# A change to a kernel

A Trainium2 kernel in raw Bass. Each change is traced through the code before it is run; then its result is given, and at the end why.

## The inputs

The reference program's inputs, by name, type and shape:

~~~text
L0_attn_a_x: float32 [8, 1024, 128]
L0_attn_a_Wqkv: float32 [384, 128]
L0_attn_a_bqkv: float32 [384]
L0_attn_a_gq: float32 [128]
L0_attn_a_gk: float32 [128]
L0_attn_a_Wout: float32 [128, 128]
L0_attn_a_bout: float32 [128]
L0_attn_a_gout: float32 [128]
L0_attn_b_time_decay: float32 [128]
L0_attn_b_time_first: float32 [128]
L0_attn_b_time_mix_k: float32 [1, 1, 128]
L0_attn_b_time_mix_v: float32 [1, 1, 128]
L0_attn_b_time_mix_r: float32 [1, 1, 128]
L0_attn_b_Wk: float32 [128, 128]
L0_attn_b_Wv: float32 [128, 128]
L0_attn_b_Wr: float32 [128, 128]
L0_attn_b_Wo: float32 [128, 128]
L0_ffn_Wr: float32 [8, 128]
L0_ffn_br: float32 [8]
L0_ffn_Wl1: float32 [8, 128, 512]
L0_ffn_bl1: float32 [8, 512]
L0_ffn_Wl2: float32 [8, 256, 128]
L0_ffn_bl2: float32 [8, 128]
L0_ffn_biases_N: float32 [8]
~~~

## The kernel

This version passes the check below. Parts that the changes do not touch are left out, as marked.

~~~python
from contextlib import ExitStack
import concourse.bass as bass
from concourse import mybir
F32 = mybir.dt.float32
BF16 = mybir.dt.bfloat16
I32 = mybir.dt.int32
U32 = mybir.dt.uint32
ALU = mybir.AluOpType
ACT = mybir.ActivationFunctionType
AX = mybir.AxisListType
P = 128
BATCH, SEQ, D = 8, 1024, 128
TOKENS = BATCH * SEQ
TPC = 4
CHUNK = TPC * P
HALVES = SEQ // CHUNK
CHUNKS = TOKENS // CHUNK
TILES = TOKENS // P
HEADS, DH = 16, 8
NE, TOPK, HID = 8, 2, 256
HCH = HID // P
REGION = TOKENS + P
STEP = 4
XTILES = -(-(TOKENS * TOPK // P + NE - 1) // STEP) * STEP
LOADED = XTILES + 4
RES_W = D + HEADS
RES_PITCH = 256
LN_EPS, RMS_EPS, LIN_EPS = 1e-5, 1.1920929e-07, 1e-6
NO_PAST = -1e38
B_QKV, B_OUT = 0, 3 * D
B_UP, B_DOWN = B_OUT + D, B_OUT + D + NE * 2 * HID
B_ALL = B_DOWN + NE * D
K_ID, K_TRI, K_BLOCK = 0, P, 2 * P
K_HEAD = 3 * P
K_IOTA = K_HEAD + HEADS
K_REGION = K_IOTA + NE
K_PART = K_REGION + NE
K_TILE = K_PART + 1
K_ALL = K_TILE + LOADED
V_DECAY, V_FIRST, V_MIXK, V_MIXV, V_MIXR = range(5)
def program(nc, x, cosine, sine, consts, w_qkv, w_out, g_qk, g_qk_swapped, g_out, bias_cols, w_router,
            router_rows, w_up, w_down, channel, w_k, w_v, w_r, w_o, out):
    with ExitStack() as ctx:
        def sb(name, shape, dt=F32):
            return ctx.enter_context(nc.sbuf_tensor(name, shape, dt))
        def sem(name):
            return ctx.enter_context(nc.semaphore(name))
        def sem2(name):
            return [sem(f"{name}{c}") for c in range(HALVES)]
        def dram(name, shape, dt=F32):
            return nc.dram_tensor(name, shape, dt).ap()
        x1_dram = dram("x1_dram", [TOKENS, D])
        x3_dram = dram("x3_dram", [TOKENS, D])
        queue_dram = dram("queue_dram", [NE * REGION, D])
        result_dram = dram("result_dram", [XTILES * P, D])
        split_dram = dram("split_dram", [3, B_ALL], BF16)
        k_sb = sb("k_sb", [P, K_ALL])
        wqkv_sb = sb("wqkv_sb", [P, 3 * D])
# ... lines 59 to 66 left out
        expo = sb("expo", [P, 4, CHUNK])
        cos_sb, sin_sb = (expo[:, 2 * i:2 * i + 2, :].rearrange("p a (t d) -> p (a t) d", d=D) for i in range(2))
        ex = sb("ex", [P, 4, CHUNK])
        past, past_j = (ex[0:1, 2 * i:2 * i + 2, :].rearrange("p a n -> p (a n)")[:, 0:(NE - 1) * LOADED].rearrange(
            "p (e t) -> p e t", e=NE - 1) for i in range(2))
        rope_c = sb("rope_c", [P, SEQ // P, 2 * D])
        rope_s = sb("rope_s", [P, SEQ // P, 2 * D])
# ... lines 74 to 87 left out
        wnow_sb = sb("wnow_sb", [P, 3, D])
        wpast_sb = sb("wpast_sb", [P, 3, D])
        wo_sb = sb("wo_sb", [P, D])
        zeros = sb("zeros", [P, D])
        ident = k_sb[:, K_ID:K_ID + P]
        xin = [sb(f"xin{c}", [P, TPC, D]) for c in range(HALVES)]
        xmid = [sb(f"xmid{c}", [P, TPC, D]) for c in range(HALVES)]
        xres = [sb(f"xres{c}", [P, TPC, D]) for c in range(HALVES)]
        hmix = sb("hmix", [P, TPC, D])
        hffn = [sb(f"hffn{c}", [P, TPC, D]) for c in range(HALVES)]
        stats = sb("stats", [P, TPC, 6])
        meanvar = sb("meanvar", [P, TPC, 2])
        deviation = sb("deviation", [P, TPC])
        rstd = sb("rstd", [P, TPC])
# ... lines 102 to 127 left out
        top_f = sb("top_f", [P, TPC, TOPK])
# ... lines 129 to 134 left out
        place_f = sb("place_f", [P, TPC, TOPK])
        place_i = [sb(f"place_i{c}", [P, TPC * TOPK], I32) for c in range(HALVES)]
        score_all = sb("score_all", [P, TILES, NE])
        onehot_all = sb("onehot_all", [P, TILES, TOPK, NE])
        place_all = sb("place_all", [P, TILES, TOPK])
        big = sb("big", [P, TILES, TOPK, NE])
        small_a = sb("small_a", [P, TILES, NE])
        top_all = sb("top_all", [P, TILES])
        gate_w = sb("gate_w", [P, TILES, TOPK])
        gate_sum = sb("gate_sum", [P, TILES])
        gate_all = sb("gate_all", [P, TILES, TOPK])
        back_f = sb("back_f", [P, TILES, TOPK])
        back_all = sb("back_all", [P, TILES, TOPK], I32)
        count = sb("count", [P, NE])
        count_i = sb("count_i", [P, NE], I32)
        ntile_i = sb("ntile_i", [P, NE], I32)
        ntile = sb("ntile", [P, NE])
        cum = sb("cum", [P, NE])
        cum_rows = sb("cum_rows", [P, NE])
        jump = sb("jump", [P, NE])
        shift8 = sb("shift8", [P, NE])
        tail_f = sb("tail_f", [P, NE])
        tail_i = sb("tail_i", [P, NE], I32)
        last_row = sb("last_row", [P, 1])
        expert_f = sb("expert_f", [1, LOADED])
        row_f = sb("row_f", [1, LOADED])
        row_g = sb("row_g", [1, LOADED])
        tile_row = sb("tile_row", [1, LOADED], I32)
        tile_expert = sb("tile_expert", [1, LOADED], I32)
        xtile = [sb(f"xtile{i}", [P, D]) for i in range(4)]
        xtile_t = [sb(f"xtile_t{i}", [P, P]) for i in range(2)]
        silu = [sb(f"silu{i}", [P, HID]) for i in range(2)]
        gated = [sb(f"gated{i}", [P, HID]) for i in range(2)]
        gated_t = [sb(f"gated_t{i}", [P, HID]) for i in range(2)]
        ytile = [sb(f"ytile{i}", [P, D]) for i in range(4)]
        back_i = [sb(f"back_i{c}", [P, TPC * TOPK], I32) for c in range(HALVES)]
        back_x = [sb(f"back_x{c}", [P, TPC * TOPK, D]) for c in range(HALVES)]
        gate = sb("gate", [P, TPC * TOPK])
        hseq = sb("hseq", [P, 1 + SEQ])
# ... lines 174 to 182 left out
        quad = ctx.enter_context(nc.psum_tensor("quad", [P, 4, 512], F32))
        bank = [ctx.enter_context(nc.psum_tensor(f"bank{i}", [P, 512], F32)) for i in range(4, 8)]
        ps_t, ps_vk, ps_out, ps_route = bank
        ps_up = [quad[:, 0, :], quad[:, 1, :]]
        ps_gt = [quad[:, 2, :], quad[:, 3, :]]
        ps_xt = [bank[0], bank[1]]
# ... lines 189 to 194 left out
        ps_out4 = ps_out[:, :].rearrange("p (j n) -> p j n", j=TPC)
        weights_in, rope_in, bias_in, split_out, rows_in = (
            sem("weights_in"), sem("rope_in"), sem("bias_in"), sem("split_out"), sem("rows_in"))
        dve_step, act_step, pool_step = sem("dve_step"), sem("act_step"), sem("pool_step")
        setup_done, split_done, decay_ready = sem("setup_done"), sem("split_done"), sem("decay_ready")
        x_loaded, combined = sem2("x_loaded"), sem("combined")
        x_stored = sem2("x_stored")
# ... lines 202 to 213 left out
        queued = sem2("queued")
        seen_ready, count_ready, tail_ready, tails_queued = (
            sem("seen_ready"), sem("count_ready"), sem("tail_ready"), sem("tails_queued"))
        table_ready, gate_in, gate_exp, back_ready = (
            sem("table_ready"), sem("gate_in"), sem("gate_exp"), sem("back_ready"))
        xtile_in = [sem(f"xtile_in{i}") for i in range(4)]
        xtile_turned, xtilet_ready, up_ready, silu_ready, gated_ready = (
            sem("xtile_turned"), sem("xtilet_ready"), sem("up_ready"), sem("silu_ready"), sem("gated_ready"))
        gated_turned, gatedt_ready, y_ready, ytile_ready = (
            sem("gated_turned"), sem("gatedt_ready"), sem("y_ready"), sem("ytile_ready"))
        y_stored = [sem(f"y_stored{i}") for i in range(4)]
        fetched, place_taken = sem2("fetched"), sem("place_taken")
        kvr_ready, expo_ready, ex_ready, er_ready = sem("kvr_ready"), sem("expo_ready"), sem("ex_ready"), sem("er_ready")
        rwkv_ready, mixed_ready = sem("rwkv_ready"), sem("mixed_ready")
        h3_ready, h3_turned, hseq_ready = sem("h3_ready"), sem("h3_turned"), sem("hseq_ready")
# ... lines 229 to 231 left out
        def rows(dram_ap, chunk):
            return dram_ap[bass.ds(chunk * CHUNK, CHUNK), :].rearrange("(j p) d -> p j d", p=P)
        FIRST, SECOND = 0, 1
        N_TURN, N_UP, N_GATE, N_BACK = XTILES + 3, XTILES + 2, XTILES + 1, XTILES
        SCATTERS = 16 * TPC * TOPK
        WEIGHTS = [(k_sb[:], consts), (wqkv_sb[:], w_qkv), (wout_sb[:], w_out), (wrouter_sb[:], w_router),
# ... lines 238 to 240 left out
        ROPE = [(cos_sb, cosine), (sin_sb, sine), (gqk_sb[:], g_qk), (gqks_sb[:], g_qk_swapped)]
        @block.sync
        def _(sp):
# ... lines 244 to 253 left out
            sp.wait_ge(split_out, 3 * 16)
            sp.wait_ge(setup_done, 1)
            sp.dma_start(bias_rows[0:3, :], split_dram).then_inc(rows_in, 16)
            def residual(b, src, dst, used, done, last):
                for c in range(HALVES):
                    if not last:
                        sp.wait_ge(used, b * HALVES + (done + c + 1))
                        sp.dma_start(xin[c][:], rows(src, b * HALVES + (HALVES + c))).then_inc(x_loaded[c], 16)
                    sp.wait_ge(xres_ready, b * HALVES + (dst[1] + c + 1))
                    sp.dma_start(rows(dst[0], b * HALVES + c), xres[c][:]).then_inc(x_stored[c], 16)
            def experts(f):
                for c in range(HALVES):
                    sp.wait_ge(queued[c], 16 + SCATTERS * BATCH * (f + 1))
                sp.wait_ge(tails_queued, 16 * NE * (f + 1))
                sp.wait_ge(table_ready, f + 1)
                def load(t, i):
                    row = sp.value_load(tile_row[0:1, bass.ds(t, 1)], min_val=0, max_val=NE * REGION - P)
                    sp.dma_start(xtile[i][:], queue_dram[bass.ds(row, P), :]).then_inc(xtile_in[i], 16)
                for t in range(STEP):
                    load(t, t)
                with sp.Fori(0, XTILES // STEP) as n:
                    for i in range(STEP):
                        sp.wait_ge(xtile_turned, n * STEP + (i + 1 + f * N_TURN))
                        load(n * STEP + (i + STEP), i)
                        sp.wait_ge(ytile_ready, n * STEP + (i + 1 + f * N_BACK))
                        sp.dma_start(result_dram[bass.ds(n * (STEP * P) + i * P, P), :], ytile[i][:]).then_inc(y_stored[i], 16)
                sp.wait_ge(xtile_in[STEP - 1], 16 * (LOADED // STEP) * (f + 1))
            with sp.Fori(0, BATCH - 1) as b:
                residual(b, x, (x1_dram, 0), xres_ready, 0, False)
            residual(BATCH - 1, x, (x1_dram, 0), xres_ready, 0, True)
# ... lines 284 to 294 left out
            def final(b, last):
                for c in range(HALVES):
                    sp.wait_ge(combined, b * HALVES + (CHUNKS + c + 1))
                    sp.dma_start(rows(out, b * HALVES + c), xmid[c][:]).then_inc(out_stored[c], 16)
                    if not last:
                        sp.dma_start(xin[c][:], rows(x3_dram, b * HALVES + (HALVES + c))).then_inc(x_loaded[c], 16)
            with sp.Fori(0, BATCH - 1) as b:
                final(b, False)
            final(BATCH - 1, True)
            for c in range(HALVES):
                sp.wait_ge(out_stored[c], 16 * (BATCH + 1))
        @block.gpsimd
        def _(pool):
            def scatter(b, c, f):
                pool.wait_ge(place_ready, b * HALVES + (c + 1 + f * CHUNKS))
                pool.sem_inc(place_taken, 1)
                for j in range(TPC):
                    for k in range(TOPK):
                        m = j * TOPK + k
                        nc.gpsimd.indirect_dma_start(
                            queue_dram, bass.IndirectOffsetOnAxis(ap=place_i[c][:, m:m + 1], axis=0),
                            hffn[c][:, j, :], None).then_inc(queued[c], 16)
            def tails(f):
                pool.wait_ge(tail_ready, f + 1)
                for e in range(NE):
                    nc.gpsimd.indirect_dma_start(
                        queue_dram, bass.IndirectOffsetOnAxis(ap=tail_i[:, e:e + 1], axis=0),
                        zeros[:], None).then_inc(tails_queued, 16)
            def fetch(b, c, f, first=False):
                n = b * HALVES + c
                pool.sem_clear(pool_step)
                if not first:
                    pool.wait_ge(combined, b * HALVES + (c - HALVES + 1 + f * CHUNKS))
                    pool.sem_inc(place_taken, 1)
                nc.gpsimd.tensor_copy(back_i[c][:].rearrange("p (j k) -> p j k", k=TOPK),
                                      back_all[:, bass.ds(n * TPC, TPC), :]).then_inc(pool_step, 1)
                pool.wait_ge(pool_step, 1)
                for m in range(TPC * TOPK):
                    nc.gpsimd.indirect_dma_start(
                        back_x[c][:, m, :], None, result_dram,
                        bass.IndirectOffsetOnAxis(ap=back_i[c][:, m:m + 1], axis=0)).then_inc(fetched[c], 16)
            def results(f):
                pool.wait_ge(back_ready, f + 1)
                for i in range(STEP):
                    pool.wait_ge(y_stored[i], 16 * (N_BACK // STEP * (f + 1) + 1))
                for c in range(HALVES):
                    fetch(0, c, f, first=True)
            pool.wait_ge(setup_done, 1)
            for c in range(HALVES):
                pool.dma_start(queue_dram[bass.ds((c + 1) * REGION - 1, 1), :], zeros[0:1, :]).then_inc(queued[c], 16)
            with pool.Fori(0, BATCH) as b:
                for c in range(HALVES):
                    scatter(b, c, FIRST)
            tails(FIRST)
            results(FIRST)
            with pool.Fori(0, BATCH - 1) as b:
                for c in range(HALVES):
                    fetch(b + 1, c, FIRST)
                    scatter(b, c, SECOND)
            for c in range(HALVES):
                scatter(BATCH - 1, c, SECOND)
            tails(SECOND)
            results(SECOND)
            with pool.Fori(1, BATCH) as b:
                for c in range(HALVES):
                    fetch(b, c, SECOND)
        @block.scalar
        def _(act):
            step = [0]
            def begin():
                act.sem_clear(act_step)
                step[0] = 0
            def settle(ins):
                step[0] += 1
                ins.then_inc(act_step, 1)
                act.wait_ge(act_step, step[0])
# ... lines 371 to 402 left out
            def route(n1):
                deviations(var2_ready, dev2_ready, n1)
                turned(h2_turned, hffn_t[:], h2t_ready, n1)
            def plan(f):
                act.wait_ge(gate_in, f + 1)
                nc.scalar.activation(small_a[:], small_a[:], ACT.Exp).then_inc(gate_exp, 1)
            def experts(f):
                T, U, G, B = f * N_TURN, f * N_UP, f * N_GATE, f * N_BACK
                def turn_x(i, n1):
                    act.wait_ge(xtile_turned, n1)
                    nc.scalar.activation(xtile_t[i][:], ps_xt[i][:, 0:P], ACT.Copy).then_inc(xtilet_ready, 1)
# ... lines 414 to 434 left out
                nc.scalar.activation(e_r, ps_r, ACT.Exp, scale=-1.0).then_inc(er_ready, 1)
                act.wait_ge(expo_ready, n1)
                nc.scalar.activation(ex[:], expo[:], ACT.Exp).then_inc(ex_ready, 1)
            for i in range(STEP):
                act.sem_inc(y_stored[i], 16)
            with act.Fori(0, BATCH) as b:
                begin()
                for c in range(HALVES):
# ... lines 443 to 455 left out
        def _(pe):
            def turn(src):
                for j in range(TPC):
                    last = nc.tensor.transpose(ps_t[:, j * P:(j + 1) * P], src[:, j, :], ident)
                return last
            def bias(dst, column, width, stop):
                return nc.tensor.matmul(dst, ones_bf[:], bias_rows[:, bass.ds(column, width)], start=False, stop=stop)
# ... lines 463 to 515 left out
            def plan(f):
                pe.wait_ge(seen_ready, (f + 1) * CHUNKS)
                nc.tensor.matmul(ps_count, ones_bf[:], seen[:], start=True, stop=True).then_inc(count_ready, 1)
            def experts(f):
                T, G, B = f * N_TURN, f * N_GATE, f * N_BACK
                loads = f * (LOADED // STEP)
                def expert(t):
                    return pe.value_load(tile_expert[0:1, bass.ds(t, 1)], min_val=0, max_val=NE - 1)
                def turn_x(i, nload):
                    pe.wait_ge(xtile_in[i], nload)
                    nc.tensor.transpose(ps_xt[i % 2][:, 0:P], xtile[i][:], ident).then_inc(xtile_turned, 1)
                def up(i, t, n1):
                    e = expert(t)
                    pe.wait_ge(xtilet_ready, n1)
                    nc.tensor.matmul(ps_up[i], xtile_t[i][:], wup_sb[:, bass.ds(e * (2 * HID), 2 * HID)], start=True, stop=False)
                    bias(ps_up[i], e * (2 * HID) + B_UP, 2 * HID, True).then_inc(up_ready, 1)
                def turn_gated(i, n1):
                    pe.wait_ge(gated_ready, n1)
                    for h in range(HCH):
                        last = nc.tensor.transpose(ps_gt[i][:, h * P:(h + 1) * P], gated[i][:, h * P:(h + 1) * P], ident)
                    last.then_inc(gated_turned, 1)
                def down(i, t, n1):
                    e = expert(t)
                    pe.wait_ge(gatedt_ready, n1)
                    for h in range(HCH):
                        nc.tensor.matmul(ps_y[i][:, 0:D], gated_t[i][:, h * P:(h + 1) * P],
                                         wdown_sb[:, bass.ds(e * (HCH * D) + h * D, D)], start=(h == 0), stop=False)
                    bias(ps_y[i][:, 0:D], e * D + B_DOWN, D, True).then_inc(y_ready, 1)
                pe.wait_ge(table_ready, f + 1)
                for t in range(2):
                    turn_x(t, 16 * (1 + loads))
                up(0, 0, 1 + T)
                turn_x(2, 16 * (1 + loads))
                up(1, 1, 2 + T)
                turn_gated(0, 1 + G)
                with pe.Fori(0, XTILES // STEP) as n:
                    for i in range(STEP):
                        turn_x((i + 3) % STEP, (n + ((i + 3) // STEP + 1 + loads)) * 16)
                        up(i % 2, n * STEP + (i + 2), n * STEP + (i + 3 + T))
                        turn_gated((i + 1) % 2, n * STEP + (i + 2 + G))
                        down(i % 2, n * STEP + i, n * STEP + (i + 1 + B))
            def mixing(b, c):
                n1 = b * HALVES + (c + 1)
                pe.wait_ge(h3_ready, n1)
# ... lines 560 to 587 left out
        def _(dve):
            step = [0]
            def begin():
                dve.sem_clear(dve_step)
                step[0] = 0
            def settle(ins):
                step[0] += 1
                ins.then_inc(dve_step, 1)
                dve.wait_ge(dve_step, step[0])
# ... lines 597 to 604 left out
            nc.vector.memset(ones8[:], 1.0)
            nc.vector.memset(ln_eps[:], LN_EPS)
            nc.vector.memset(rms_eps[:], RMS_EPS)
            nc.vector.memset(zeros[:], 0.0)
            nc.vector.memset(hseq[:, 0:1], 0.0)
            nc.vector.memset(top[:, 0:1], NO_PAST)
            nc.vector.memset(num[:, 0:1], 0.0)
            nc.vector.memset(den[:, 0:1], 0.0)
            for c in range(HALVES):
                nc.vector.memset(vpad[c][:], 1.0)
            dve.wait_ge(weights_in, 16 * len(WEIGHTS))
            nc.vector.tensor_copy(tri_bf[:], k_sb[:, K_TRI:K_TRI + P]).then_inc(setup_done, 1)
            dve.wait_ge(rope_in, 16 * len(ROPE))
            for half in range(2):
                cols = slice(half * D, (half + 1) * D)
# ... lines 620 to 628 left out
            def layernorm(src, dst, var, dev, normed, n1):
# ... lines 630 to 635 left out
                dve.wait_ge(dev, n1)
                settle(nc.vector.reciprocal(rstd[:], deviation[:]))
                for j in range(TPC):
                    last = nc.vector.tensor_scalar(dst[:, j, :], src[:, j, :], meanvar[:, j, 0:1], rstd[:, j:j + 1],
                                                   ALU.subtract, ALU.mult)
                last.then_inc(normed, 1)
            def route(b, c, n1, chunk, f):
# ... lines 643 to 645 left out
                settle(nc.vector.tensor_tensor(score[:], ps_score, rows_sb[:, None, 0:NE].to_broadcast([P, TPC, NE]), ALU.add))
                settle(nc.vector.tensor_tensor(biased[:], score[:], rows_sb[:, None, NE:2 * NE].to_broadcast([P, TPC, NE]), ALU.add))
                nc.vector.tensor_copy(score_all[:, bass.ds(chunk * TPC, TPC), :], score[:])
                for j in range(TPC):
                    last = nc.vector.max(top8[:, j, :], biased[:, j, :])
                settle(last)
                for j in range(TPC):
                    last = nc.vector.max_index(top_at[:, j, :], top8[:, j, :], biased[:, j, :])
                settle(last)
                settle(nc.vector.tensor_copy(top_f[:], top_at[:, :, 0:TOPK]))
                settle(nc.vector.tensor_tensor(
                    onehot[:], top_f[:, :, :, None].to_broadcast([P, TPC, TOPK, NE]),
                    k_sb[:, None, None, K_IOTA:K_IOTA + NE].to_broadcast([P, TPC, TOPK, NE]), ALU.is_equal))
                nc.vector.tensor_tensor(member[:], onehot[:, :, 0, :], onehot[:, :, 1, :], ALU.add).then_inc(member_ready, 1)
# ... lines 660 to 664 left out
                settle(nc.vector.tensor_tensor(picked[:], onehot[:], place8[:, :, None, :].to_broadcast([P, TPC, TOPK, NE]), ALU.mult))
                settle(nc.vector.tensor_reduce(place_f[:], picked[:], AX.X, ALU.add))
                nc.vector.tensor_copy(place_i[c][:], place_f[:].rearrange("p j k -> p (j k)")).then_inc(place_ready, 1)
                nc.vector.tensor_copy(place_all[:, bass.ds(chunk * TPC, TPC), :], place_f[:])
            def plan(f):
                begin()
                dve.wait_ge(count_ready, f + 1)
# ... lines 672 to 679 left out
                settle(nc.vector.tensor_tensor_scan(cum[:], ones8[:], ntile[:], 0.0, ALU.mult, ALU.add))
                nc.vector.tensor_scalar(cum_rows[:], cum[:], float(P), None, ALU.mult)
                nc.vector.tensor_scalar(jump[:], ntile[:], -float(P), float(REGION), ALU.mult, ALU.add)
                nc.vector.tensor_scalar(last_row[:], count[:, NE - 1:NE], float((NE - 1) * REGION), None, ALU.add)
                settle(nc.vector.tensor_tensor(shift8[:], cum[:], ntile[:], ALU.subtract))
                settle(nc.vector.scalar_tensor_tensor(shift8[:], shift8[:], float(P), k_sb[:, K_REGION:K_REGION + NE], ALU.mult, ALU.subtract))
                tile_at = k_sb[0:1, K_TILE:K_TILE + LOADED]
                shape = [1, NE - 1, LOADED]
                settle(nc.vector.tensor_tensor(past, tile_at[:, None, :].to_broadcast(shape),
                                               cum_rows[0:1, 0:NE - 1, None].to_broadcast(shape), ALU.is_ge))
                settle(nc.vector.tensor_tensor(past_j, past, jump[0:1, 0:NE - 1, None].to_broadcast(shape), ALU.mult))
                nc.vector.tensor_reduce(expert_f[:], past.rearrange("p e t -> p t e"), AX.X, ALU.add)
                settle(nc.vector.tensor_reduce(row_f[:], past_j.rearrange("p e t -> p t e"), AX.X, ALU.add))
                nc.vector.tensor_copy(tile_expert[:], expert_f[:])
                settle(nc.vector.tensor_tensor(row_g[:], row_f[:], tile_at, ALU.add))
                nc.vector.tensor_scalar(tile_row[:], row_g[:], last_row[0:1, :], None, ALU.min).then_inc(table_ready, 1)
                settle(nc.vector.tensor_tensor(big[:], onehot_all[:], shift8[:, None, None, :].to_broadcast([P, TILES, TOPK, NE]), ALU.mult))
                settle(nc.vector.tensor_reduce(back_f[:], big[:], AX.X, ALU.add))
                nc.vector.tensor_tensor(back_all[:], back_f[:], place_all[:], ALU.add).then_inc(back_ready, 1)
                settle(nc.vector.tensor_reduce(top_all[:], score_all[:], AX.X, ALU.max))
                nc.vector.tensor_tensor(small_a[:], score_all[:], top_all[:, :, None].to_broadcast([P, TILES, NE]), ALU.subtract).then_inc(gate_in, 1)
                dve.wait_ge(gate_exp, f + 1)
# ... lines 702 to 705 left out
                settle(nc.vector.tensor_tensor(gate_all[:], gate_w[:], gate_sum[:, :, None].to_broadcast([P, TILES, TOPK]), ALU.mult))
            def experts(f):
                U, G = f * N_UP, f * N_GATE
                def gate_up(i, n1):
                    dve.wait_ge(silu_ready, n1)
                    nc.vector.tensor_tensor(gated[i][:], silu[i][:], ps_up[i][:, HID:2 * HID], ALU.mult).then_inc(gated_ready, 1)
                def turn(i, n1):
                    dve.wait_ge(gated_turned, n1)
                    nc.vector.tensor_copy(gated_t[i][:], ps_gt[i][:, 0:HID]).then_inc(gatedt_ready, 1)
                gate_up(0, 1 + U)
                with dve.Fori(0, XTILES // STEP) as n:
                    for i in range(STEP):
                        turn(i % 2, n * STEP + (i + 1 + G))
                        gate_up((i + 1) % 2, n * STEP + (i + 2 + U))
            def combine(b, c, f):
                n = b * HALVES + c
                settle(nc.vector.tensor_copy(gate[:].rearrange("p (j k) -> p j k", k=TOPK), gate_all[:, bass.ds(n * TPC, TPC), :]))
                dve.wait_ge(x_loaded[c], (b + (1 + (f + 1) * BATCH)) * 16)
                dve.wait_ge(fetched[c], (b + (1 + f * BATCH)) * SCATTERS)
                if f == SECOND:
                    dve.wait_ge(out_stored[c], (b + 1) * 16)
                for k in range(TOPK):
# ... lines 728 to 833 left out
def kernel(**inputs):
# ... lines 835 to 837 left out
    def wide(v):
        return np.ascontiguousarray(np.broadcast_to(v.reshape(1, -1), (P, v.size)))
    def dense(a):
        return np.ascontiguousarray(a)
# ... lines 842 to 847 left out
    by_feature = lambda t: dense(np.tile(np.repeat(t, 2, axis=1), (1, HEADS)).reshape(SEQ // P, P, D).transpose(1, 0, 2))
    sign = np.tile(np.array([-1.0, 1.0], np.float32), D // 2)
    cosine = by_feature(np.cos(angle).astype(np.float32))
    sine = dense(by_feature(np.sin(angle).astype(np.float32)) * sign)
    consts = np.zeros((P, K_ALL), np.float32)
    part, feature = np.arange(P), np.arange(D)
# ... lines 854 to 858 left out
    consts[:, K_REGION:K_REGION + NE] = np.arange(NE) * REGION
    consts[:, K_PART] = part
    consts[:, K_TILE:K_TILE + LOADED] = np.arange(LOADED) * P
    swap = lambda g: g.reshape(-1, 2)[:, ::-1].reshape(-1)
    biases = np.concatenate([at("bqkv"), at("bout"), ff("bl1").reshape(-1), ff("bl2").reshape(-1)])
    arrays = {
        "x": dense(at("x").reshape(TOKENS, D)),
# ... lines 866 to 878 left out
    args = {name: nc.dram_tensor(name, v.shape, mybir.dt.from_np(v.dtype), kind="ExternalInput").ap()
            for name, v in arrays.items()}
    out = nc.dram_tensor("out", (TOKENS, D), F32, kind="ExternalOutput").ap()
# ... lines 882 to 885 left out
~~~

## The check

Each version is built for the chip and then run in the instruction-level simulator with its race detector on. The run must end, and the outputs must be finite and agree with the reference within bounds. A version can fail by a data race, a semaphore race, a deadlock, NaN or inf, wrong values, a read of memory that it has not written, or a refusal by the build. The simulator fills memory that was never written with NaN and refuses most reads of bytes that still belong to an earlier tile. The race detector takes semaphore waits and drains, with what follows from them, as order. Queue order serves between TensorE's matmuls and transposes, except in the row-tile case below; on another engine it does not order a compute instruction's write after an earlier compute instruction's read, whatever the distance. It also counts as data races, when nothing orders them, two engines on one PSUM bank and 32-partition quadrant, reads included; two matmuls from different row tiles of one tiling mode into one bank and quadrant; and two Pool instructions in which different Q7 cores both read or both write the same 16 partitions, the cores being counted from each operand's start partition. A wait on an engine's compute instruction covers its earlier compute instructions. Most reads of SBUF or PSUM bytes last written under another tensor's name are refused, padding included.

## Change 1, to the kernel above

~~~diff
--- before.py
+++ after.py
@@ -19,10 +19,12 @@
 HEADS, DH = 16, 8
 NE, TOPK, HID = 8, 2, 256
 HCH = HID // P
+ROW_W = D + 2
+NO_RESULT = TOKENS * TOPK
 REGION = TOKENS + P
-STEP = 4
+STEP = 8
 XTILES = -(-(TOKENS * TOPK // P + NE - 1) // STEP) * STEP
-LOADED = XTILES + 4
+LOADED = XTILES + STEP
 RES_W = D + HEADS
 RES_PITCH = 256
 LN_EPS, RMS_EPS, LIN_EPS = 1e-5, 1.1920929e-07, 1e-6
@@ -36,7 +38,8 @@
 K_REGION = K_IOTA + NE
 K_PART = K_REGION + NE
 K_TILE = K_PART + 1
-K_ALL = K_TILE + LOADED
+K_TOKEN = K_TILE + LOADED
+K_ALL = K_TOKEN + TILES
 V_DECAY, V_FIRST, V_MIXK, V_MIXV, V_MIXR = range(5)
 def program(nc, x, cosine, sine, consts, w_qkv, w_out, g_qk, g_qk_swapped, g_out, bias_cols, w_router,
             router_rows, w_up, w_down, channel, w_k, w_v, w_r, w_o, out):
@@ -51,8 +54,8 @@
             return nc.dram_tensor(name, shape, dt).ap()
         x1_dram = dram("x1_dram", [TOKENS, D])
         x3_dram = dram("x3_dram", [TOKENS, D])
-        queue_dram = dram("queue_dram", [NE * REGION, D])
-        result_dram = dram("result_dram", [XTILES * P, D])
+        queue_dram = dram("queue_dram", [NE * REGION, ROW_W])
+        result_dram = dram("result_dram", [NO_RESULT + P + STEP, D])
         split_dram = dram("split_dram", [3, B_ALL], BF16)
         k_sb = sb("k_sb", [P, K_ALL])
         wqkv_sb = sb("wqkv_sb", [P, 3 * D])
@@ -67,7 +70,7 @@
         expo = sb("expo", [P, 4, CHUNK])
         cos_sb, sin_sb = (expo[:, 2 * i:2 * i + 2, :].rearrange("p a (t d) -> p (a t) d", d=D) for i in range(2))
         ex = sb("ex", [P, 4, CHUNK])
-        past, past_j = (ex[0:1, 2 * i:2 * i + 2, :].rearrange("p a n -> p (a n)")[:, 0:(NE - 1) * LOADED].rearrange(
+        past, past_j = (ex[:, 2 * i:2 * i + 2, :].rearrange("p a n -> p (a n)")[:, 0:(NE - 1) * LOADED].rearrange(
             "p (e t) -> p e t", e=NE - 1) for i in range(2))
         rope_c = sb("rope_c", [P, SEQ // P, 2 * D])
         rope_s = sb("rope_s", [P, SEQ // P, 2 * D])
@@ -88,13 +91,13 @@
         wnow_sb = sb("wnow_sb", [P, 3, D])
         wpast_sb = sb("wpast_sb", [P, 3, D])
         wo_sb = sb("wo_sb", [P, D])
-        zeros = sb("zeros", [P, D])
+        tail_rows = sb("tail_rows", [P, ROW_W])
         ident = k_sb[:, K_ID:K_ID + P]
         xin = [sb(f"xin{c}", [P, TPC, D]) for c in range(HALVES)]
         xmid = [sb(f"xmid{c}", [P, TPC, D]) for c in range(HALVES)]
         xres = [sb(f"xres{c}", [P, TPC, D]) for c in range(HALVES)]
         hmix = sb("hmix", [P, TPC, D])
-        hffn = [sb(f"hffn{c}", [P, TPC, D]) for c in range(HALVES)]
+        hffn = [sb(f"hffn{c}", [P, TPC, ROW_W]) for c in range(HALVES)]
         stats = sb("stats", [P, TPC, 6])
         meanvar = sb("meanvar", [P, TPC, 2])
         deviation = sb("deviation", [P, TPC])
@@ -136,15 +139,12 @@
         place_i = [sb(f"place_i{c}", [P, TPC * TOPK], I32) for c in range(HALVES)]
         score_all = sb("score_all", [P, TILES, NE])
         onehot_all = sb("onehot_all", [P, TILES, TOPK, NE])
-        place_all = sb("place_all", [P, TILES, TOPK])
         big = sb("big", [P, TILES, TOPK, NE])
         small_a = sb("small_a", [P, TILES, NE])
         top_all = sb("top_all", [P, TILES])
         gate_w = sb("gate_w", [P, TILES, TOPK])
         gate_sum = sb("gate_sum", [P, TILES])
         gate_all = sb("gate_all", [P, TILES, TOPK])
-        back_f = sb("back_f", [P, TILES, TOPK])
-        back_all = sb("back_all", [P, TILES, TOPK], I32)
         count = sb("count", [P, NE])
         count_i = sb("count_i", [P, NE], I32)
         ntile_i = sb("ntile_i", [P, NE], I32)
@@ -152,22 +152,21 @@
         cum = sb("cum", [P, NE])
         cum_rows = sb("cum_rows", [P, NE])
         jump = sb("jump", [P, NE])
-        shift8 = sb("shift8", [P, NE])
         tail_f = sb("tail_f", [P, NE])
         tail_i = sb("tail_i", [P, NE], I32)
         last_row = sb("last_row", [P, 1])
-        expert_f = sb("expert_f", [1, LOADED])
+        expert_all = sb("expert_all", [P, LOADED])
         row_f = sb("row_f", [1, LOADED])
         row_g = sb("row_g", [1, LOADED])
         tile_row = sb("tile_row", [1, LOADED], I32)
         tile_expert = sb("tile_expert", [1, LOADED], I32)
-        xtile = [sb(f"xtile{i}", [P, D]) for i in range(4)]
+        xtile = [sb(f"xtile{i}", [P, ROW_W]) for i in range(STEP)]
+        result_row = [sb(f"result_row{i}", [P, 1], I32) for i in range(STEP)]
         xtile_t = [sb(f"xtile_t{i}", [P, P]) for i in range(2)]
         silu = [sb(f"silu{i}", [P, HID]) for i in range(2)]
         gated = [sb(f"gated{i}", [P, HID]) for i in range(2)]
         gated_t = [sb(f"gated_t{i}", [P, HID]) for i in range(2)]
-        ytile = [sb(f"ytile{i}", [P, D]) for i in range(4)]
-        back_i = [sb(f"back_i{c}", [P, TPC * TOPK], I32) for c in range(HALVES)]
+        ytile = [sb(f"ytile{i}", [P, D]) for i in range(STEP)]
         back_x = [sb(f"back_x{c}", [P, TPC * TOPK, D]) for c in range(HALVES)]
         gate = sb("gate", [P, TPC * TOPK])
         hseq = sb("hseq", [P, 1 + SEQ])
@@ -195,7 +194,7 @@
         ps_out4 = ps_out[:, :].rearrange("p (j n) -> p j n", j=TPC)
         weights_in, rope_in, bias_in, split_out, rows_in = (
             sem("weights_in"), sem("rope_in"), sem("bias_in"), sem("split_out"), sem("rows_in"))
-        dve_step, act_step, pool_step = sem("dve_step"), sem("act_step"), sem("pool_step")
+        dve_step, act_step = sem("dve_step"), sem("act_step")
         setup_done, split_done, decay_ready = sem("setup_done"), sem("split_done"), sem("decay_ready")
         x_loaded, combined = sem2("x_loaded"), sem("combined")
         x_stored = sem2("x_stored")
@@ -214,15 +213,14 @@
         queued = sem2("queued")
         seen_ready, count_ready, tail_ready, tails_queued = (
             sem("seen_ready"), sem("count_ready"), sem("tail_ready"), sem("tails_queued"))
-        table_ready, gate_in, gate_exp, back_ready = (
-            sem("table_ready"), sem("gate_in"), sem("gate_exp"), sem("back_ready"))
-        xtile_in = [sem(f"xtile_in{i}") for i in range(4)]
+        table_ready, gate_in, gate_exp = sem("table_ready"), sem("gate_in"), sem("gate_exp")
+        xtile_in = [sem(f"xtile_in{i}") for i in range(STEP)]
         xtile_turned, xtilet_ready, up_ready, silu_ready, gated_ready = (
             sem("xtile_turned"), sem("xtilet_ready"), sem("up_ready"), sem("silu_ready"), sem("gated_ready"))
         gated_turned, gatedt_ready, y_ready, ytile_ready = (
             sem("gated_turned"), sem("gatedt_ready"), sem("y_ready"), sem("ytile_ready"))
-        y_stored = [sem(f"y_stored{i}") for i in range(4)]
-        fetched, place_taken = sem2("fetched"), sem("place_taken")
+        y_stored = [sem(f"y_stored{i}") for i in range(STEP)]
+        results_in, place_taken = sem2("results_in"), sem("place_taken")
         kvr_ready, expo_ready, ex_ready, er_ready = sem("kvr_ready"), sem("expo_ready"), sem("ex_ready"), sem("er_ready")
         rwkv_ready, mixed_ready = sem("rwkv_ready"), sem("mixed_ready")
         h3_ready, h3_turned, hseq_ready = sem("h3_ready"), sem("h3_turned"), sem("hseq_ready")
@@ -254,11 +252,17 @@
             sp.wait_ge(split_out, 3 * 16)
             sp.wait_ge(setup_done, 1)
             sp.dma_start(bias_rows[0:3, :], split_dram).then_inc(rows_in, 16)
+            def load_results(chunk, c):
+                rows_of = result_dram[bass.ds(chunk * (CHUNK * TOPK), CHUNK * TOPK), :]
+                sp.dma_start(back_x[c][:].rearrange("p (j k) d -> p j k d", k=TOPK),
+                             rows_of.rearrange("(j p k) d -> p j k d", p=P, k=TOPK)).then_inc(results_in[c], 16)
             def residual(b, src, dst, used, done, last):
                 for c in range(HALVES):
                     if not last:
                         sp.wait_ge(used, b * HALVES + (done + c + 1))
                         sp.dma_start(xin[c][:], rows(src, b * HALVES + (HALVES + c))).then_inc(x_loaded[c], 16)
+                        if src is x1_dram:
+                            load_results(b * HALVES + (HALVES + c), c)
                     sp.wait_ge(xres_ready, b * HALVES + (dst[1] + c + 1))
                     sp.dma_start(rows(dst[0], b * HALVES + c), xres[c][:]).then_inc(x_stored[c], 16)
             def experts(f):
@@ -273,11 +277,13 @@
                     load(t, t)
                 with sp.Fori(0, XTILES // STEP) as n:
                     for i in range(STEP):
-                        sp.wait_ge(xtile_turned, n * STEP + (i + 1 + f * N_TURN))
+                        sp.wait_ge(gated_ready, n * STEP + (i + 1 + f * N_GATE))
                         load(n * STEP + (i + STEP), i)
-                        sp.wait_ge(ytile_ready, n * STEP + (i + 1 + f * N_BACK))
-                        sp.dma_start(result_dram[bass.ds(n * (STEP * P) + i * P, P), :], ytile[i][:]).then_inc(y_stored[i], 16)
-                sp.wait_ge(xtile_in[STEP - 1], 16 * (LOADED // STEP) * (f + 1))
+                for i in range(STEP):
+                    sp.wait_ge(xtile_in[i], 16 * (LOADED // STEP) * (f + 1))
+                    sp.wait_ge(y_stored[i], 16 * (N_BACK // STEP * (f + 1) + 1))
+                for c in range(HALVES):
+                    load_results(c, c)
             with sp.Fori(0, BATCH - 1) as b:
                 residual(b, x, (x1_dram, 0), xres_ready, 0, False)
             residual(BATCH - 1, x, (x1_dram, 0), xres_ready, 0, True)
@@ -298,6 +304,7 @@
                     sp.dma_start(rows(out, b * HALVES + c), xmid[c][:]).then_inc(out_stored[c], 16)
                     if not last:
                         sp.dma_start(xin[c][:], rows(x3_dram, b * HALVES + (HALVES + c))).then_inc(x_loaded[c], 16)
+                        load_results(b * HALVES + (HALVES + c), c)
             with sp.Fori(0, BATCH - 1) as b:
                 final(b, False)
             final(BATCH - 1, True)
@@ -319,45 +326,30 @@
                 for e in range(NE):
                     nc.gpsimd.indirect_dma_start(
                         queue_dram, bass.IndirectOffsetOnAxis(ap=tail_i[:, e:e + 1], axis=0),
-                        zeros[:], None).then_inc(tails_queued, 16)
-            def fetch(b, c, f, first=False):
-                n = b * HALVES + c
-                pool.sem_clear(pool_step)
-                if not first:
-                    pool.wait_ge(combined, b * HALVES + (c - HALVES + 1 + f * CHUNKS))
-                    pool.sem_inc(place_taken, 1)
-                nc.gpsimd.tensor_copy(back_i[c][:].rearrange("p (j k) -> p j k", k=TOPK),
-                                      back_all[:, bass.ds(n * TPC, TPC), :]).then_inc(pool_step, 1)
-                pool.wait_ge(pool_step, 1)
-                for m in range(TPC * TOPK):
-                    nc.gpsimd.indirect_dma_start(
-                        back_x[c][:, m, :], None, result_dram,
-                        bass.IndirectOffsetOnAxis(ap=back_i[c][:, m:m + 1], axis=0)).then_inc(fetched[c], 16)
-            def results(f):
-                pool.wait_ge(back_ready, f + 1)
-                for i in range(STEP):
-                    pool.wait_ge(y_stored[i], 16 * (N_BACK // STEP * (f + 1) + 1))
-                for c in range(HALVES):
-                    fetch(0, c, f, first=True)
+                        tail_rows[:], None).then_inc(tails_queued, 16)
+            def experts(f):
+                with pool.Fori(0, XTILES // STEP) as n:
+                    for i in range(STEP):
+                        pool.wait_ge(ytile_ready, n * STEP + (i + 1 + f * N_BACK))
+                        pool.sem_inc(place_taken, 1)
+                        nc.gpsimd.indirect_dma_start(
+                            result_dram, bass.IndirectOffsetOnAxis(ap=result_row[i][:, 0:1], axis=0),
+                            ytile[i][:], None).then_inc(y_stored[i], 16)
             pool.wait_ge(setup_done, 1)
             for c in range(HALVES):
-                pool.dma_start(queue_dram[bass.ds((c + 1) * REGION - 1, 1), :], zeros[0:1, :]).then_inc(queued[c], 16)
+                pool.dma_start(queue_dram[bass.ds((c + 1) * REGION - 1, 1), :], tail_rows[0:1, :]).then_inc(queued[c], 16)
+            for i in range(STEP):
+                pool.dma_start(result_dram[bass.ds(NO_RESULT + P + i, 1), :], tail_rows[0:1, 0:D]).then_inc(y_stored[i], 16)
             with pool.Fori(0, BATCH) as b:
                 for c in range(HALVES):
                     scatter(b, c, FIRST)
             tails(FIRST)
-            results(FIRST)
-            with pool.Fori(0, BATCH - 1) as b:
-                for c in range(HALVES):
-                    fetch(b + 1, c, FIRST)
+            experts(FIRST)
+            with pool.Fori(0, BATCH) as b:
+                for c in range(HALVES):
                     scatter(b, c, SECOND)
-            for c in range(HALVES):
-                scatter(BATCH - 1, c, SECOND)
             tails(SECOND)
-            results(SECOND)
-            with pool.Fori(1, BATCH) as b:
-                for c in range(HALVES):
-                    fetch(b, c, SECOND)
+            experts(SECOND)
         @block.scalar
         def _(act):
             step = [0]
@@ -435,8 +427,6 @@
                 nc.scalar.activation(e_r, ps_r, ACT.Exp, scale=-1.0).then_inc(er_ready, 1)
                 act.wait_ge(expo_ready, n1)
                 nc.scalar.activation(ex[:], expo[:], ACT.Exp).then_inc(ex_ready, 1)
-            for i in range(STEP):
-                act.sem_inc(y_stored[i], 16)
             with act.Fori(0, BATCH) as b:
                 begin()
                 for c in range(HALVES):
@@ -456,7 +446,7 @@
         def _(pe):
             def turn(src):
                 for j in range(TPC):
-                    last = nc.tensor.transpose(ps_t[:, j * P:(j + 1) * P], src[:, j, :], ident)
+                    last = nc.tensor.transpose(ps_t[:, j * P:(j + 1) * P], src[:, j, 0:D], ident)
                 return last
             def bias(dst, column, width, stop):
                 return nc.tensor.matmul(dst, ones_bf[:], bias_rows[:, bass.ds(column, width)], start=False, stop=stop)
@@ -523,9 +513,8 @@
                     return pe.value_load(tile_expert[0:1, bass.ds(t, 1)], min_val=0, max_val=NE - 1)
                 def turn_x(i, nload):
                     pe.wait_ge(xtile_in[i], nload)
-                    nc.tensor.transpose(ps_xt[i % 2][:, 0:P], xtile[i][:], ident).then_inc(xtile_turned, 1)
-                def up(i, t, n1):
-                    e = expert(t)
+                    nc.tensor.transpose(ps_xt[i % 2][:, 0:P], xtile[i][:, 0:D], ident).then_inc(xtile_turned, 1)
+                def up(i, e, n1):
                     pe.wait_ge(xtilet_ready, n1)
                     nc.tensor.matmul(ps_up[i], xtile_t[i][:], wup_sb[:, bass.ds(e * (2 * HID), 2 * HID)], start=True, stop=False)
                     bias(ps_up[i], e * (2 * HID) + B_UP, 2 * HID, True).then_inc(up_ready, 1)
@@ -534,8 +523,7 @@
                     for h in range(HCH):
                         last = nc.tensor.transpose(ps_gt[i][:, h * P:(h + 1) * P], gated[i][:, h * P:(h + 1) * P], ident)
                     last.then_inc(gated_turned, 1)
-                def down(i, t, n1):
-                    e = expert(t)
+                def down(i, e, n1):
                     pe.wait_ge(gatedt_ready, n1)
                     for h in range(HCH):
                         nc.tensor.matmul(ps_y[i][:, 0:D], gated_t[i][:, h * P:(h + 1) * P],
@@ -544,16 +532,18 @@
                 pe.wait_ge(table_ready, f + 1)
                 for t in range(2):
                     turn_x(t, 16 * (1 + loads))
-                up(0, 0, 1 + T)
+                up(0, expert(0), 1 + T)
                 turn_x(2, 16 * (1 + loads))
-                up(1, 1, 2 + T)
+                up(1, expert(1), 2 + T)
                 turn_gated(0, 1 + G)
                 with pe.Fori(0, XTILES // STEP) as n:
+                    e = [expert(n * STEP + t) for t in range(2)]
                     for i in range(STEP):
+                        e.append(expert(n * STEP + (i + 2)))
                         turn_x((i + 3) % STEP, (n + ((i + 3) // STEP + 1 + loads)) * 16)
-                        up(i % 2, n * STEP + (i + 2), n * STEP + (i + 3 + T))
+                        up(i % 2, e[i + 2], n * STEP + (i + 3 + T))
                         turn_gated((i + 1) % 2, n * STEP + (i + 2 + G))
-                        down(i % 2, n * STEP + i, n * STEP + (i + 1 + B))
+                        down(i % 2, e[i], n * STEP + (i + 1 + B))
             def mixing(b, c):
                 n1 = b * HALVES + (c + 1)
                 pe.wait_ge(h3_ready, n1)
@@ -605,7 +595,8 @@
             nc.vector.memset(ones8[:], 1.0)
             nc.vector.memset(ln_eps[:], LN_EPS)
             nc.vector.memset(rms_eps[:], RMS_EPS)
-            nc.vector.memset(zeros[:], 0.0)
+            nc.vector.memset(tail_rows[:, 0:D], 0.0)
+            nc.vector.memset(tail_rows[:, D + 1:ROW_W], -1.0)
             nc.vector.memset(hseq[:, 0:1], 0.0)
             nc.vector.memset(top[:, 0:1], NO_PAST)
             nc.vector.memset(num[:, 0:1], 0.0)
@@ -613,6 +604,7 @@
             for c in range(HALVES):
                 nc.vector.memset(vpad[c][:], 1.0)
             dve.wait_ge(weights_in, 16 * len(WEIGHTS))
+            nc.vector.tensor_scalar(tail_rows[:, D:D + 1], k_sb[:, K_PART:K_PART + 1], float(NO_RESULT), None, ALU.add)
             nc.vector.tensor_copy(tri_bf[:], k_sb[:, K_TRI:K_TRI + P]).then_inc(setup_done, 1)
             dve.wait_ge(rope_in, 16 * len(ROPE))
             for half in range(2):
@@ -636,7 +628,7 @@
                 dve.wait_ge(dev, n1)
                 settle(nc.vector.reciprocal(rstd[:], deviation[:]))
                 for j in range(TPC):
-                    last = nc.vector.tensor_scalar(dst[:, j, :], src[:, j, :], meanvar[:, j, 0:1], rstd[:, j:j + 1],
+                    last = nc.vector.tensor_scalar(dst[:, j, 0:D], src[:, j, :], meanvar[:, j, 0:1], rstd[:, j:j + 1],
                                                    ALU.subtract, ALU.mult)
                 last.then_inc(normed, 1)
             def route(b, c, n1, chunk, f):
@@ -646,6 +638,7 @@
                 settle(nc.vector.tensor_tensor(score[:], ps_score, rows_sb[:, None, 0:NE].to_broadcast([P, TPC, NE]), ALU.add))
                 settle(nc.vector.tensor_tensor(biased[:], score[:], rows_sb[:, None, NE:2 * NE].to_broadcast([P, TPC, NE]), ALU.add))
                 nc.vector.tensor_copy(score_all[:, bass.ds(chunk * TPC, TPC), :], score[:])
+                nc.vector.tensor_copy(hffn[c][:, :, D], k_sb[:, bass.ds(chunk * TPC + K_TOKEN, TPC)])
                 for j in range(TPC):
                     last = nc.vector.max(top8[:, j, :], biased[:, j, :])
                 settle(last)
@@ -653,6 +646,7 @@
                     last = nc.vector.max_index(top_at[:, j, :], top8[:, j, :], biased[:, j, :])
                 settle(last)
                 settle(nc.vector.tensor_copy(top_f[:], top_at[:, :, 0:TOPK]))
+                nc.vector.tensor_copy(hffn[c][:, :, D + 1], top_f[:, :, 1])
                 settle(nc.vector.tensor_tensor(
                     onehot[:], top_f[:, :, :, None].to_broadcast([P, TPC, TOPK, NE]),
                     k_sb[:, None, None, K_IOTA:K_IOTA + NE].to_broadcast([P, TPC, TOPK, NE]), ALU.is_equal))
@@ -665,7 +659,6 @@
                 settle(nc.vector.tensor_tensor(picked[:], onehot[:], place8[:, :, None, :].to_broadcast([P, TPC, TOPK, NE]), ALU.mult))
                 settle(nc.vector.tensor_reduce(place_f[:], picked[:], AX.X, ALU.add))
                 nc.vector.tensor_copy(place_i[c][:], place_f[:].rearrange("p j k -> p (j k)")).then_inc(place_ready, 1)
-                nc.vector.tensor_copy(place_all[:, bass.ds(chunk * TPC, TPC), :], place_f[:])
             def plan(f):
                 begin()
                 dve.wait_ge(count_ready, f + 1)
@@ -680,22 +673,17 @@
                 settle(nc.vector.tensor_tensor_scan(cum[:], ones8[:], ntile[:], 0.0, ALU.mult, ALU.add))
                 nc.vector.tensor_scalar(cum_rows[:], cum[:], float(P), None, ALU.mult)
                 nc.vector.tensor_scalar(jump[:], ntile[:], -float(P), float(REGION), ALU.mult, ALU.add)
-                nc.vector.tensor_scalar(last_row[:], count[:, NE - 1:NE], float((NE - 1) * REGION), None, ALU.add)
-                settle(nc.vector.tensor_tensor(shift8[:], cum[:], ntile[:], ALU.subtract))
-                settle(nc.vector.scalar_tensor_tensor(shift8[:], shift8[:], float(P), k_sb[:, K_REGION:K_REGION + NE], ALU.mult, ALU.subtract))
-                tile_at = k_sb[0:1, K_TILE:K_TILE + LOADED]
-                shape = [1, NE - 1, LOADED]
+                settle(nc.vector.tensor_scalar(last_row[:], count[:, NE - 1:NE], float((NE - 1) * REGION), None, ALU.add))
+                tile_at = k_sb[:, K_TILE:K_TILE + LOADED]
+                shape = [P, NE - 1, LOADED]
                 settle(nc.vector.tensor_tensor(past, tile_at[:, None, :].to_broadcast(shape),
-                                               cum_rows[0:1, 0:NE - 1, None].to_broadcast(shape), ALU.is_ge))
-                settle(nc.vector.tensor_tensor(past_j, past, jump[0:1, 0:NE - 1, None].to_broadcast(shape), ALU.mult))
-                nc.vector.tensor_reduce(expert_f[:], past.rearrange("p e t -> p t e"), AX.X, ALU.add)
-                settle(nc.vector.tensor_reduce(row_f[:], past_j.rearrange("p e t -> p t e"), AX.X, ALU.add))
-                nc.vector.tensor_copy(tile_expert[:], expert_f[:])
-                settle(nc.vector.tensor_tensor(row_g[:], row_f[:], tile_at, ALU.add))
+                                               cum_rows[:, 0:NE - 1, None].to_broadcast(shape), ALU.is_ge))
+                settle(nc.vector.tensor_tensor(past_j[0:1], past[0:1], jump[0:1, 0:NE - 1, None].to_broadcast([1, NE - 1, LOADED]), ALU.mult))
+                nc.vector.tensor_reduce(expert_all[:], past.rearrange("p e t -> p t e"), AX.X, ALU.add)
+                settle(nc.vector.tensor_reduce(row_f[:], past_j[0:1].rearrange("p e t -> p t e"), AX.X, ALU.add))
+                nc.vector.tensor_copy(tile_expert[:], expert_all[0:1, :])
+                settle(nc.vector.tensor_tensor(row_g[:], row_f[:], tile_at[0:1], ALU.add))
                 nc.vector.tensor_scalar(tile_row[:], row_g[:], last_row[0:1, :], None, ALU.min).then_inc(table_ready, 1)
-                settle(nc.vector.tensor_tensor(big[:], onehot_all[:], shift8[:, None, None, :].to_broadcast([P, TILES, TOPK, NE]), ALU.mult))
-                settle(nc.vector.tensor_reduce(back_f[:], big[:], AX.X, ALU.add))
-                nc.vector.tensor_tensor(back_all[:], back_f[:], place_all[:], ALU.add).then_inc(back_ready, 1)
                 settle(nc.vector.tensor_reduce(top_all[:], score_all[:], AX.X, ALU.max))
                 nc.vector.tensor_tensor(small_a[:], score_all[:], top_all[:, :, None].to_broadcast([P, TILES, NE]), ALU.subtract).then_inc(gate_in, 1)
                 dve.wait_ge(gate_exp, f + 1)
@@ -706,22 +694,29 @@
                 settle(nc.vector.tensor_tensor(gate_all[:], gate_w[:], gate_sum[:, :, None].to_broadcast([P, TILES, TOPK]), ALU.mult))
             def experts(f):
                 U, G = f * N_UP, f * N_GATE
+                def place(i, t, n):
+                    dve.wait_ge(xtile_in[i], (n + (1 + f * (LOADED // STEP))) * 16)
+                    dve.wait_ge(y_stored[i], (n + (1 + f * (N_BACK // STEP))) * 16)
+                    nc.vector.scalar_tensor_tensor(result_row[i][:], xtile[i][:, D + 1:ROW_W], expert_all[:, bass.ds(t, 1)],
+                                                   xtile[i][:, D:D + 1], ALU.is_equal, ALU.add)
                 def gate_up(i, n1):
                     dve.wait_ge(silu_ready, n1)
                     nc.vector.tensor_tensor(gated[i][:], silu[i][:], ps_up[i][:, HID:2 * HID], ALU.mult).then_inc(gated_ready, 1)
                 def turn(i, n1):
                     dve.wait_ge(gated_turned, n1)
                     nc.vector.tensor_copy(gated_t[i][:], ps_gt[i][:, 0:HID]).then_inc(gatedt_ready, 1)
+                place(0, 0, 0)
                 gate_up(0, 1 + U)
                 with dve.Fori(0, XTILES // STEP) as n:
                     for i in range(STEP):
                         turn(i % 2, n * STEP + (i + 1 + G))
+                        place((i + 1) % STEP, n * STEP + (i + 1), n + (i + 1) // STEP)
                         gate_up((i + 1) % 2, n * STEP + (i + 2 + U))
             def combine(b, c, f):
                 n = b * HALVES + c
                 settle(nc.vector.tensor_copy(gate[:].rearrange("p (j k) -> p j k", k=TOPK), gate_all[:, bass.ds(n * TPC, TPC), :]))
                 dve.wait_ge(x_loaded[c], (b + (1 + (f + 1) * BATCH)) * 16)
-                dve.wait_ge(fetched[c], (b + (1 + f * BATCH)) * SCATTERS)
+                dve.wait_ge(results_in[c], (b + (1 + f * BATCH)) * 16)
                 if f == SECOND:
                     dve.wait_ge(out_stored[c], (b + 1) * 16)
                 for k in range(TOPK):
@@ -859,6 +854,7 @@
     consts[:, K_REGION:K_REGION + NE] = np.arange(NE) * REGION
     consts[:, K_PART] = part
     consts[:, K_TILE:K_TILE + LOADED] = np.arange(LOADED) * P
+    consts[:, K_TOKEN:K_TOKEN + TILES] = (np.arange(TILES)[None, :] * P + part[:, None]) * TOPK
     swap = lambda g: g.reshape(-1, 2)[:, ::-1].reshape(-1)
     biases = np.concatenate([at("bqkv"), at("bout"), ff("bl1").reshape(-1), ff("bl2").reshape(-1)])
     arrays = {
~~~

### Trace

1. The diff, hunk by hunk.
- Constants: STEP 4→8, LOADED=XTILES+STEP, ROW_W=130, NO_RESULT=16384, K_TOKEN (64 columns of `k_sb`).
- DRAM: `queue_dram` rows 130 wide, `result_dram` 16384+128+8 rows.
- SBUF: `past`/`past_j` on all partitions; `tail_rows` for `zeros`; wider `hffn`; `place_all`, `back_f`, `back_all`, `shift8`, `back_i` gone; `expert_all`; eight `xtile`, `ytile`, `result_row`.
- Semaphores: `pool_step`, `back_ready`, `fetched` gone; `results_in`; eight each of `xtile_in`, `y_stored`.
- SP: `load_results`; `load` waits `gated_ready`; final waits on every slot.
- Pool: fetches gone, `experts` scatters `ytile[i]` by `result_row[i]`; initial DMAs raise `y_stored`.
- ACT: the `y_stored` increments gone.
- PE: `0:D` slices, expert numbers kept in a list.
- DVE: `tail_rows` setup, two columns of `hffn`, new `plan` tail, `place`, `combine` waits `results_in`.

2. Constants. TOKENS*TOPK//P = 128, plus 7 is 135, rounded to 8: XTILES=136, 17 trips. LOADED=144. N_TURN=139, N_UP=138, N_GATE=137, N_BACK=136. `past` needs 7*144=1008 elements and has 1024. Growth of SBUF is near 3 KB per partition (xtile +2112, ytile +2048, k_sb +272, removed arrays about -1600). The full total cannot be formed from the printed lines.

3. Does `xtile` survive its readers? Load of tile t+8 waits `gated_ready` ≥ t+1 (+137f). `gate_up(t)` follows `place(t)` on DVE, and it waits `silu_ready`, which follows up(t) and so the transpose of tile t. First trip: tile 8 waits 1. Last: tile 143 waits 136, of 137 given. Each slot gets 1+17=18 loads = 16*18 per layer, which SP waits for on all eight slots. PE waits for tile t=n*8+i+3 at (t//8+1+18f)*16: tile 3 at 16, tile 138 in slot 2 at 18*16. The counts meet. Layer two's first loads follow `table_ready` 2, which depends on PE's `count_ready` and on DVE program order, so tiles 136 to 138 have been read.

4. Is `result_row[i]` safe? `place(t)` waits `y_stored[i]` ≥ (t//8+1+17f)*16, that is, all earlier scatters of that slot. The initial Pool DMA gives the first 16. Tile 136 waits 18*16, reached by scatter 128. Scatter t waits `ytile_ready` ≥ t+1, reached through down(t), `gatedt_ready` t+1 and DVE `turn(t)`, which comes after `place(t)`. RAW and WAR close. The ACT lines that write `ytile` are left out (experts); their wait is not seen.

5. Can `place(t+1)` deadlock with the new wait? It needs scatter t-7. PE's down(t-7) needs turn_gated(t-6) and up(t-5), whose DVE inputs have already been given when DVE has done gate_up(t). SP has loaded tile t-4 after gated t-12. No cycle in the printed lines.

6. Values in the index. Column D is token*2; column D+1 is the second choice. `scalar_tensor_tensor` gives (second == expert) + token*2, i.e. row token*2+k, exact in fp32. `expert_all` counts cumulative ends not above tile*128 on every partition, and `count` is broadcast by the ones matmul. Tail rows carry -1 and 16384+p, giving row 16384+p. Both inputs and the pointer are fp32 SBUF at partition 0. The Trainium skill does not say whether a register-offset pointer scalar is refused by the builder; no line shows a refusal.

7. Who writes the new columns? `hffn[c][:, :, D]` and D+1 are written in `route` and covered by later settles before `place_ready`. `tail_rows` column D is written just before the copy that raises `setup_done`. Both readers are behind those counts. The wait that protects `hffn` from an older scatter is left out (layernorm, route); the new writes follow the layernorm writes to the same buffer.

8. `load_results`. Row j*256+p*2+k of a 1024-row block lands in `back_x[c]` at m=j*2+k, matching the former order. Layer one: one load after `experts` plus seven gives 8*16 for each c; `combine` waits (b+1+8f)*16. Chunk max is 15. SP waits `y_stored[i]` ≥ 16*18 for all i first, so all real rows 0..16383 have landed. The residual calls with x1_dram are left out; reuse of `back_x` in `final` is behind `combined`.

9. PE's list: at most index 16*8+9=137 < 144; e[i+2] belongs to tile n*8+i+2 and e[i] to tile n*8+i. Ten values stay per trip; nothing printed limits them.

10. Are the scatters' destinations in `result_dram` disjoint? Real rows are: each (token, k) occurs once. Tail rows are not: every tile maps its tails to 16384+p, p in 0..127. Real tiles number at most 135, so tile 135 always lies past them. Its row is clamped by `last_row` to the last expert's 128 tail rows, so it writes all of 16384..16511.

11. Does tile 134 also touch them? With 135 real tiles, all eight experts have a partial last tile, so tile 134 has tail rows, starting with p=0. With fewer, tile 134 is wholly tails. Either way scatters 134 and 135 both write row 16384, for any routing. With about 132 real tiles, four whole tiles overlap.

12. What orders scatter 134 before 135? Pool's lines are `pool.wait_ge(ytile_ready, n * STEP + (i + 1 + f * N_BACK))`, the sem_inc and the DMA. Scatter 135 waits only for ytile_ready 136. `place(135)` waits slot 7, i.e. scatter 127. Scatter 134's completion raises `y_stored[6]`, whose printed waiters are DVE's `place` for slot 6 (none after tile 134 in this layer) and SP after the loop. The Trainium skill says that two DMAs through the same queue or engine are not ordered in their writes and that only the completion semaphore is. In the old version each result tile had its own rows, and the concurrent queue scatters also wrote disjoint rows, so the passing run does not test this overlap.

13. Does it harm values? Rows from 16384 on are never loaded, so outputs stay right; the only consequence is two unordered writes to the same DRAM bytes. Whether the detector resolves indirect destinations row by row is not shown. The old code's many concurrent scatters into `queue_dram` show only that it does not take the whole tensor as written.

14. Weighing. Slots, counts, indices and read coverage close. The one fault is the shared dump rows: it is met on every schedule, at the latest by tiles 134 and 135 of the first layer. The forecast is a DRAM data race; the main doubt is whether the detector resolves indirect rows, in which failing the version would pass.

Verdict before the run: it fails with a data race (chance of passing: 44 in 100).

### Result

The version failed with a data race.

~~~text
RaceCondition: Single-core race (core 0)
WRITE(result_dram) without proper synchronization with prior op WRITE(result_dram) that updates y_stored4 to 256, but this WRITE only waited on y_stored4 >= 240. Both are SDMA packets (numbered per (queue, engine) ring, over the whole run, in the order their producers registered them): prior is packet #262 on SWDGE queue 0 (qPoolDynamic) engine 2; current is packet #263 on SWDGE queue 0 (qPoolDynamic) engine 8: different SDMA engines of one queue, and nothing but a waited semaphore orders packets across engines. Remedy: wait the earlier DMA's semaphore before issuing the later one, or keep eve [cut]
Prior Instruction I-1072 :  PL DMACopy out=[dt.float32@result_dram_set:[[128, 16520], [1, 128]]] in=[dt.float32@ytile4_set:[[128, 128], [1, 128]], dt.int32@result_row4_set:[[1, 128], [1, 1]], R[Pool_last_index_1070]] queue=qPoolDynamic mode=Copy oob_is_err=True cce_op=AluOpType.bypass single_packet=False ant_dge_precooked=False  update:S[y_stored4]+=16
Current Instruction I-1079 :  PL DMACopy out=[dt.float32@result_dram_set:[[128, 16520], [1, 128]]] in=[dt.float32@ytile5_set:[[128, 128], [1, 128]], dt.int32@result_row5_set:[[1, 128], [1, 1]], R[Pool_last_index_1077]] queue=qPoolDynamic mode=Copy oob_is_err=True cce_op=AluOpType.bypass single_packet=False ant_dge_precooked=False  update:S[y_stored5]+=16
~~~

## Trying a fix

Step 12 found it: Pool orders no scatter after the previous one. `y_stored4` at 256 is tile 116; I-1079 is tile 117 in slot 5, and 240 covers only tile 108. Both tiles likely hold tail rows. Every scatter must wait for its predecessor's completion.

~~~diff
--- before.py
+++ after.py
@@ -332,4 +332,5 @@
                     for i in range(STEP):
                         pool.wait_ge(ytile_ready, n * STEP + (i + 1 + f * N_BACK))
+                        pool.wait_ge(y_stored[(i - 1) % STEP], (n + ((i + STEP - 1) // STEP + 1 + f * (N_BACK // STEP))) * 16)
                         pool.sem_inc(place_taken, 1)
                         nc.gpsimd.indirect_dma_start(
~~~

Slot 0 waits for slot 7 at 16*(n+1+17f), every other slot for its predecessor at 16*(n+2+17f). Tile 117 then waits `y_stored4` at 256, and layer two starts behind 288. Each wait needs only scatters already issued, so no cycle arises, and the chain orders all writes to the shared rows. The remaining risk is a fault hidden until now in the second layer, or in left-out waits for `ytile`. Chance of passing: 83 in 100.

The patched version passed the check.

The run confirms that the missing order between scatters was the reported race and that adding it removes the race in the simulator; the patched version was not run on a chip. That the two writes meet in the dump rows follows from the code, since each real row is written once per layer; the patch orders every scatter and so does not single out those rows. At least 128 tiles are real, so tile 117 holds tail rows only if it is the last tile of its expert. As tile 116 must hold them too, tile 117 would be the only tile of its expert. The routing that would show this is not printed. "Every scatter must wait for its predecessor's completion" is too strong: the patch adds more order than needed. Dump rows of each slot's own would also do, since `place` already orders scatters of one slot. "only scatters already issued" omits the initial DMA of slot 7.

## Why change 1 failed

The rule is in the message (nothing but a waited semaphore orders packets across engines) and in the Trainium skill's DMA page, which says the same of DMAs on one queue. Before the change each result tile had its own rows, so the stores of one layer needed no order among themselves. Now every tile with tail rows writes them from row 16384 on, and Pool issued each scatter without waiting for the one before.

`load_results` reads rows 0 to 16383 only, so on a chip the unordered writes would touch bytes nobody reads: only the checker objects. That is reasoned from the code and not run on a chip.

The trace in hindsight. The forecast was right. Steps 10 to 12 decided it, and they hold. The trace named tiles 134 and 135 as the latest certain pair; the reported pair is earlier, which its "at the latest" allows. The result bears on the doubt of step 13: the detector did not report the first neighbouring tiles, so it likely resolves indirect rows. Steps 4, 6 and 8 rested partly on left-out lines (the ACT writes of `ytile`, how `plan` forms `count`, the residual calls), and the patched version bears them out in the simulator. Step 6's doubt about the register-offset scalar is settled for the build.

To carry over. When contiguous stores become indirect scatters with padding sent to dump rows, check whether two scatters in flight can name the same dump row and whether the later one is ordered, by waits or an explicit drain, behind the earlier one's completion; the check asks for this even if nobody reads those rows.
